# First-round layernorm before the MoE moved from the Vector to the Scalar engine, and the GRU weight split moved into the slot loop

A Trainium2 kernel in raw Bass, reviewed for correctness before it was run.

## The reference

~~~python
import numpy as np
import jax
import jax.numpy as jnp
def _softmax(x, axis=-1):
    return jax.nn.softmax(x, axis=axis)
def _gelu(x):
    return jax.nn.gelu(x, approximate=True)
def _silu(x):
    return jax.nn.silu(x)
def _sigmoid(x):
    return jax.nn.sigmoid(x)
def _layernorm(x, axis=-1, eps=1e-05):
    m = jnp.mean(x, axis=axis, keepdims=True)
    v = jnp.var(x, axis=axis, keepdims=True)
    return (x - m) / jnp.sqrt(v + eps)
def _scatter_add(tgt, idx, src, axis=0):
    return tgt.at[idx].add(src)
def _segment_sum(src, seg, n):
    return jax.ops.segment_sum(src, seg, n)
kernel_name = 'mk_xattn_ffn_d1_seqx_r8_fe9202'
def setup_inputs(seed: int=0):
    np.random.seed(seed)
    _w = jnp.asarray
    def _rec_inputs():
        import jax
        import jax.numpy as jnp
        _rk = jax.random.key(seed)
        x = -9.806e-05 + 1 * jax.random.normal(jax.random.fold_in(_rk, 1), (32, 128, 128), jnp.float32)
        _lenS = 128 - jax.random.randint(jax.random.fold_in(_rk, 7), (32,), 0, max(1, 128 // 4) + 1, jnp.int32)
        _lenS2 = 128 - jax.random.randint(jax.random.fold_in(_rk, 8), (32,), 0, max(1, 128 // 4) + 1, jnp.int32)
        _ctx_1024P = jax.random.normal(jax.random.fold_in(_rk, 11), (32, 16, 128), jnp.float32)
        _ctx_1024c = jax.random.dirichlet(jax.random.fold_in(_rk, 511), 0.3 * jnp.ones((16,), jnp.float32), (32, 128))
        _ctx_1024t = jnp.einsum('bsk,bkd->bsd', _ctx_1024c, _ctx_1024P)
        _ctx_1024t = _ctx_1024t * jax.lax.rsqrt(jnp.mean(jnp.square(_ctx_1024t)) + 1e-12) * 0.953939
        ctx_1024 = -1.52775e-05 + 0.999936 * (_ctx_1024t + 0.3 * jax.random.normal(jax.random.fold_in(_rk, 611), (32, 128, 128), jnp.float32))
        return (x, ctx_1024)
    x, ctx_1024 = _rec_inputs()
    def _L0_xattn_setup():
        import jax, jax.numpy as jnp
        import numpy as np
        D = 128
        NUM_ITERS = 3
        EPS = 1e-06
        SCALE = D ** (-0.5)
        def rmsnorm(x, w, eps=EPS):
            return x * jax.lax.rsqrt(jnp.mean(x * x, axis=-1, keepdims=True) + eps) * w
        def gru_cell(x, h, wih, whh, bih, bhh):
            gx = x @ wih.T + bih
            gh = h @ whh.T + bhh
            xr, xz, xn = jnp.split(gx, 3, axis=-1)
            hr, hz, hn = jnp.split(gh, 3, axis=-1)
            r = jax.nn.sigmoid(xr + hr)
            z = jax.nn.sigmoid(xz + hz)
            n = jnp.tanh(xn + r * hn)
            return (1.0 - z) * n + z * h
        key = jax.random.key(seed)
        ks = jax.random.split(key, 8)
        B, K, M, d = (8, 64, 512, D)
        w_std = d ** (-0.5)
        return {'slots': jax.random.normal(ks[0], (B, K, d), jnp.float32), 'P': jax.random.normal(ks[1], (B, M, d), jnp.float32), 'Wq': jax.random.normal(ks[2], (d, d), jnp.float32) * w_std, 'Wk': jax.random.normal(ks[3], (d, d), jnp.float32) * w_std, 'Wv': jax.random.normal(ks[4], (d, d), jnp.float32) * w_std, 'gru_wih': jax.random.normal(ks[5], (3 * d, d), jnp.float32) * w_std, 'gru_whh': jax.random.normal(ks[6], (3 * d, d), jnp.float32) * w_std, 'gru_bih': jnp.zeros((3 * d,), jnp.float32), 'gru_bhh': jnp.zeros((3 * d,), jnp.float32), 'slot_norm_w': jnp.ones((d,), jnp.float32), 'input_norm_w': jnp.ones((d,), jnp.float32)}
    _L0_xattn_all = _L0_xattn_setup()
    _L0_xattn_in = {k: v for k, v in _L0_xattn_all.items() if k in ('Wq', 'Wk', 'Wv', 'gru_wih', 'gru_whh', 'gru_bih', 'gru_bhh', 'slot_norm_w', 'input_norm_w')}
    del _L0_xattn_all
    def _L0_ffn_setup():
        import jax, jax.numpy as jnp
        import numpy as np
        B, S, D, F, E, K = (2, 256, 128, 512, 8, 2)
        key = jax.random.key(seed)
        ks = jax.random.split(key, 5)
        x = jax.random.normal(ks[0], (B, S, D), dtype=jnp.float32)
        Wg = jax.random.normal(ks[1], (D, E), dtype=jnp.float32) * 0.02
        W1 = jax.random.normal(ks[2], (E, D, F), dtype=jnp.float32) * 0.02
        b1 = jnp.zeros((E, F), dtype=jnp.float32)
        W2 = jax.random.normal(ks[3], (E, F, D), dtype=jnp.float32) * 0.02
        b2 = jnp.zeros((E, D), dtype=jnp.float32)
        return {'x': x, 'Wg': Wg, 'W1': W1, 'b1': b1, 'W2': W2, 'b2': b2}
    _L0_ffn_all = _L0_ffn_setup()
    _L0_ffn_in = {k: v for k, v in _L0_ffn_all.items() if k in ('Wg', 'W1', 'b1', 'W2', 'b2')}
    del _L0_ffn_all
    return {'x': x, 'ctx_1024': ctx_1024, 'L0_xattn_Wq': _L0_xattn_in['Wq'], 'L0_xattn_Wk': _L0_xattn_in['Wk'], 'L0_xattn_Wv': _L0_xattn_in['Wv'], 'L0_xattn_gru_wih': _L0_xattn_in['gru_wih'], 'L0_xattn_gru_whh': _L0_xattn_in['gru_whh'], 'L0_xattn_gru_bih': _L0_xattn_in['gru_bih'], 'L0_xattn_gru_bhh': _L0_xattn_in['gru_bhh'], 'L0_xattn_slot_norm_w': _L0_xattn_in['slot_norm_w'], 'L0_xattn_input_norm_w': _L0_xattn_in['input_norm_w'], 'L0_ffn_Wg': _L0_ffn_in['Wg'], 'L0_ffn_W1': _L0_ffn_in['W1'], 'L0_ffn_b1': _L0_ffn_in['b1'], 'L0_ffn_W2': _L0_ffn_in['W2'], 'L0_ffn_b2': _L0_ffn_in['b2']}
def reference(x, ctx_1024, L0_xattn_Wq, L0_xattn_Wk, L0_xattn_Wv, L0_xattn_gru_wih, L0_xattn_gru_whh, L0_xattn_gru_bih, L0_xattn_gru_bhh, L0_xattn_slot_norm_w, L0_xattn_input_norm_w, L0_ffn_Wg, L0_ffn_W1, L0_ffn_b1, L0_ffn_W2, L0_ffn_b2):
    import jax
    import jax.numpy as jnp
    def _L0_xattn_ref(slots, P, Wq, Wk, Wv, gru_wih, gru_whh, gru_bih, gru_bhh, slot_norm_w, input_norm_w):
        import jax, jax.numpy as jnp
        import numpy as np
        D = 128
        NUM_ITERS = 3
        EPS = 1e-06
        SCALE = D ** (-0.5)
        def rmsnorm(x, w, eps=EPS):
            return x * jax.lax.rsqrt(jnp.mean(x * x, axis=-1, keepdims=True) + eps) * w
        def gru_cell(x, h, wih, whh, bih, bhh):
            gx = x @ wih.T + bih
            gh = h @ whh.T + bhh
            xr, xz, xn = jnp.split(gx, 3, axis=-1)
            hr, hz, hn = jnp.split(gh, 3, axis=-1)
            r = jax.nn.sigmoid(xr + hr)
            z = jax.nn.sigmoid(xz + hz)
            n = jnp.tanh(xn + r * hn)
            return (1.0 - z) * n + z * h
        Pn = rmsnorm(P, input_norm_w)
        k_proj = Pn @ Wk.T
        v_proj = Pn @ Wv.T
        for _ in range(NUM_ITERS):
            sn = rmsnorm(slots, slot_norm_w)
            q_proj = sn @ Wq.T
            scores = jnp.einsum('bkd,bmd->bkm', q_proj, k_proj) * SCALE
            attn = jax.nn.softmax(scores, axis=-2)
            attn = attn / (jnp.sum(attn, axis=-1, keepdims=True) + EPS)
            updates = jnp.einsum('bkm,bmd->bkd', attn, v_proj)
            slots = gru_cell(updates, slots, gru_wih, gru_whh, gru_bih, gru_bhh)
        return slots
    def _L0_ffn_ref(x, Wg, W1, b1, W2, b2):
        import jax, jax.numpy as jnp
        import numpy as np
        B, S, D, F, E, K = (2, 256, 128, 512, 8, 2)
        b, s, d = x.shape
        e = Wg.shape[1]
        T = b * s
        C = 2 * K * T // e
        xt = x.reshape(T, d)
        logits = xt.astype(jnp.float32) @ Wg.astype(jnp.float32)
        gates = jax.nn.softmax(logits, axis=-1)
        idx1 = jnp.argmax(gates, axis=-1)
        mask1 = jax.nn.one_hot(idx1, e, dtype=gates.dtype)
        gate1 = jnp.sum(gates * mask1, axis=-1)
        logits2 = jnp.where(mask1 > 0, -jnp.inf, logits)
        idx2 = jnp.argmax(logits2, axis=-1)
        mask2 = jax.nn.one_hot(idx2, e, dtype=gates.dtype)
        gate2 = jnp.sum(gates * mask2, axis=-1)
        denom = gate1 + gate2 + 1e-09
        w1 = gate1 / denom
        w2 = gate2 / denom
        p1 = jnp.cumsum(mask1, axis=0) - mask1
        pos1 = jnp.sum(p1 * mask1, axis=-1).astype(jnp.int32)
        off = jnp.sum(mask1, axis=0)
        p2 = jnp.cumsum(mask2, axis=0) - mask2 + off[None, :]
        pos2 = jnp.sum(p2 * mask2, axis=-1).astype(jnp.int32)
        keep1 = (pos1 < C).astype(xt.dtype)
        keep2 = (pos2 < C).astype(xt.dtype)
        pos1 = jnp.clip(pos1, 0, C - 1)
        pos2 = jnp.clip(pos2, 0, C - 1)
        xe = jnp.zeros((e, C, d), dtype=xt.dtype)
        xe = xe.at[idx1, pos1].add(xt * keep1[:, None])
        xe = xe.at[idx2, pos2].add(xt * keep2[:, None])
        h = jax.nn.gelu(jnp.einsum('ecd,edf->ecf', xe, W1) + b1[:, None, :], approximate=False)
        ye = jnp.einsum('ecf,efd->ecd', h, W2) + b2[:, None, :]
        out = ye[idx1, pos1] * (w1 * keep1)[:, None] + ye[idx2, pos2] * (w2 * keep2)[:, None]
        return out.reshape(b, s, d)
    x = x + _L0_xattn_ref(_layernorm(x, axis=-1), ctx_1024, L0_xattn_Wq, L0_xattn_Wk, L0_xattn_Wv, L0_xattn_gru_wih, L0_xattn_gru_whh, L0_xattn_gru_bih, L0_xattn_gru_bhh, L0_xattn_slot_norm_w, L0_xattn_input_norm_w)
    x = x + _L0_ffn_ref(_layernorm(x, axis=-1), L0_ffn_Wg, L0_ffn_W1, L0_ffn_b1, L0_ffn_W2, L0_ffn_b2)
    return x
_drawn_inputs = setup_inputs
def setup_inputs(seed=0):
    import zlib
    import numpy as np
    out = dict(_drawn_inputs(seed))
    spreads = {'L0_xattn_gru_bih': (0.0, 0.1),
     'L0_xattn_gru_bhh': (0.0, 0.1),
     'L0_xattn_slot_norm_w': (1.0, 0.6),
     'L0_xattn_input_norm_w': (1.0, 0.2),
     'L0_ffn_b1': (0.0, 0.596),
     'L0_ffn_b2': (0.0, 0.1)}
    factors = {}
    for name, (base, spread) in spreads.items():
        noise = np.random.default_rng([zlib.crc32(name.encode()), seed]).standard_normal(out[name].shape)
        drawn = base * np.exp(spread * noise) if base else spread * noise
        out[name] = jnp.asarray(drawn.astype(out[name].dtype))
    for name, factor in factors.items():
        out[name] = (out[name] * factor).astype(out[name].dtype)
    return out
~~~

## The kernel before

This version passed the check below.

Parts that the change does not touch are left out, as marked.

~~~python
from contextlib import ExitStack
import concourse.bass as bass
from concourse import mybir
F32 = mybir.dt.float32
F32R = mybir.dt.float32r
BF16 = mybir.dt.bfloat16
U32 = mybir.dt.uint32
I32 = mybir.dt.int32
ALU = mybir.AluOpType
ACT = mybir.ActivationFunctionType
AX = mybir.AxisListType
P = 128
def xattn_moe_kernel(nc, x, ctx, proj, gru, columns, Wg, W1, b1, W2, b2, out):
    B, S, D = x.shape
    E, _, F = W1.shape
    TOP = 2
    T = B * S
    CAP = 2 * TOP * T // E
    NTOK = T // P
    GB = 4
    NG = B // GB
    LANES = 4
    ROUNDS = NG // LANES
    ITERS = 3
    GW = GB * S
    FC = F // P
    TILES = TOP * T // P + E - 1
    NJ = TILES + TILES % 2
    SCALE = float(D) ** -0.5
    LOG_P = P.bit_length() - 1
    INVALID = 16384.0
    ln_dram = nc.dram_tensor("ln_rows", [T, D], F32, kind="Internal").ap()
    y_dram = nc.dram_tensor("expert_rows", [TOP * T, D], F32, kind="Internal").ap()
    bias_dram = nc.dram_tensor("bias_parts", [3, E * D], BF16, kind="Internal").ap()
# ... lines 35 to 37 left out
    with ExitStack() as stack:
        def sb(name, shape, dt=F32):
            return stack.enter_context(nc.sbuf_tensor(name, shape, dt))
        def psum(name):
            return stack.enter_context(nc.psum_tensor(name, [P, 512], F32))
        def sem(name):
            return stack.enter_context(nc.semaphore(name))
# ... lines 45 to 58 left out
        WIH, WHH = 0, 1
# ... lines 60 to 74 left out
        hT = [sb(f"hT{l}", [P, GB, S]) for l in range(LANES)]
        work = [sb(f"work{l}", [P, GB, P]) for l in range(LANES)]
        prob = [sb(f"prob{l}", [P, GB, S]) for l in range(LANES)]
        tr = [sb(f"tr{l}", [P, GB, S]) for l in range(LANES)]
        tz = [sb(f"tz{l}", [P, GB, S]) for l in range(LANES)]
        hn = [sb(f"hn{l}", [P, GB, S]) for l in range(LANES)]
        kq = [sb(f"kq{l}", [P, GB, P]) for l in range(LANES)]
        v = [sb(f"v{l}", [P, GB, D + 1]) for l in range(LANES)]
        rms = [sb(f"rms{l}", [P, GB]) for l in range(LANES)]
        peak = [sb(f"peak{l}", [P, GB]) for l in range(LANES)]
        uT, h_hi, h_lo, u_hi, u_lo = (
            [sb(f"{name}{l}", [P, GB, S], dt) for l in range(2)] * 2
            for name, dt in (("uT", F32), ("h_hi", F32R), ("h_lo", F32R), ("u_hi", F32R), ("u_lo", F32R)))
        zsum = [sb(f"zsum{l}", [P, GB]) for l in range(LANES)]
        zinv = [sb(f"zinv{l}", [P, GB]) for l in range(LANES)]
        asum = [sb(f"asum{l}", [P, GB]) for l in range(LANES)]
        ainv = [sb(f"ainv{l}", [P, GB]) for l in range(LANES)]
        stats = [sb(f"stats{l}", [P, GB, 6]) for l in range(LANES)]
        moments = [sb(f"moments{l}", [P, GB, 2]) for l in range(LANES)]
        rstd = [sb(f"rstd{l}", [P, GB]) for l in range(LANES)]
        csum = [sb(f"csum{l}", [P, GB]) for l in range(LANES)]
        crms = [sb(f"crms{l}", [P, GB]) for l in range(LANES)]
        x2 = sb("x2", [P, NTOK, D])
        logits = sb("logits", [P, NTOK, E])
        top8 = sb("top8", [P, NTOK, E])
        top8_at = sb("top8_at", [P, NTOK, E], U32)
        NP = TOP * NTOK
        iota_i = sb("iota_i", [P, P], I32)
        iota_f = sb("iota_f", [P, P])
        iota_b = sb("iota_b", [P, P], BF16)
        row_i = sb("row_i", [P, 1], I32)
        row_f = sb("row_f", [P, 1])
        restart = sb("restart", [P, E, NTOK])
        at = sb("at", [P, TOP, NTOK])
        mask = sb("mask", [P, TOP, E, NTOK], BF16)
        either = sb("either", [P, E, NTOK], BF16)
        upto = sb("upto", [P, E, NTOK])
        place = sb("place", [P, E, NTOK])
        picked = sb("picked", [P, TOP, E, NTOK])
# ... lines 114 to 146 left out
        RB = 4
# ... lines 148 to 162 left out
        s_bpart, s_bstore, s_brow, s_bzero = (sem("bias_part"), sem("bias_parts_stored"),
                                             sem("bias_rows_loaded"), sem("bias_rows_zeroed"))
        s_iota, s_iotaf = sem("iotas"), sem("iotas_float")
        s_route, s_mask, s_count = sem("routing_step"), sem("mask"), sem("counts")
        s_hott, s_hot, s_hotv, s_far, s_intile, s_hotrow, s_hotuse, s_table, s_texp = (
            sem(n) for n in ("tile_one_hots", "tile_values", "row_values", "row_distances", "row_in_tile", "row_one_hots", "one_hots_used", "table", "tile_expert"))
        s_shift, s_gexp = sem("logits_shifted"), sem("gate_exps")
        s_gate = sem("gates_step")
        s_go = sem("rows_may_move")
        s_fcol, s_tcol = sem("from_column"), sem("to_column")
        s_rows = [sem(f"rows_gathered{b}") for b in range(RB)]
        s_back = [sem(f"rows_scattered{b}") for b in range(RB)]
        s_xp, s_xe, s_w1, s_hp, s_ge, s_yp, s_ye = (
            sem(n) for n in ("rows_turned", "rows_turned_copied", "w1_copied", "hidden_product", "hidden_gelu",
                             "out_product", "out_copied"))
        s_yload = [sem(f"y_loaded{l}") for l in range(LANES)]
        s_first, s_both, s_out = sem("first_choice_added"), sem("both_added"), sem("out_stored")
        s_xload, s_cload = lane_sems("x_loaded"), lane_sems("ctx_loaded")
        s_fst_ = lane_sems("ln_stored")
        s_csq, s_cms, s_crms, s_cn, s_cT, s_cTe, s_kq, s_kqe, s_v, s_ve = (
            sem(n) for n in ("ctx_squares", "ctx_mean_square", "ctx_rms", "ctx_normed", "ctx_turned",
                                   "ctx_turned_copied", "kq_product", "kq_copied", "v_product", "v_copied"))
        s_xst, s_xmo, s_xve, s_xrs, s_xn_, s_xT = (
            sem(n) for n in ("x_stats", "x_moments", "x_variance", "x_rstd", "x_normed", "x_turned"))
        s_h0, s_h = sem("h_started"), sem("h_updated")
        s_sq, s_ssq, s_ms, s_rms, s_sc, s_scs, s_scT = (
            sem(n) for n in ("h_squares", "h_square_sum", "h_mean_square", "h_rms", "scores",
                                   "scores_scaled", "scores_turned"))
        s_pk, s_sub, s_exp, s_zs, s_zi, s_at = (
            sem(n) for n in ("peak", "scores_shifted", "exp", "exp_sum", "exp_inverse", "attn"))
        s_ase, s_ai, s_u, s_un, s_uT, s_uTe = (
            sem(n) for n in ("attn_sum_copied", "attn_inverse", "update_product",
                                   "update_normed", "update_turned", "update_copied"))
        s_R, s_HN, s_Z, s_XN, s_tr, s_hn, s_tz = (
            sem(n) for n in ("r_product", "hn_product", "z_product", "xn_product", "r_tanh", "hn_copied",
                                   "z_tanh"))
        s_hhi, s_hlo, s_ulo = sem("h_high_part"), sem("h_low_part"), sem("update_low_part")
        s_rh, s_npre, s_n, s_hmn, s_zh = (
            sem(n) for n in ("r_times_hn", "n_sum", "n_tanh", "h_minus_n", "z_times"))
        s_hf, s_x2, s_fst, s_fmo, s_fve, s_frs, s_fln, s_fT, s_fTe, s_lg, s_lge, s_top, s_topi = (
            sem(n) for n in ("h_turned_back", "x2_ready", "x2_stats", "x2_moments", "x2_variance",
                                   "x2_rstd", "x2_normed", "ln_turned", "ln_turned_copied",
                                   "logits_product", "logits_copied", "top8_found", "top8_indexed"))
        def nth(l, n):
            return LANES * n + l + 1
        def wait_h(eng, l, n):
            if n % ITERS == 0:
                eng.wait_ge(s_h0, nth(l, n // ITERS))
            else:
                eng.wait_ge(s_h, nth(l, n - 1))
        ITER = ["score", "attend", "gates", "update"]
        CYCLE = len(ITER) * ITERS + 1
        LEAD_IN = 3
        SLOTS = LEAD_IN + CYCLE * ROUNDS + LANES
        def slots_of(r):
            start = LEAD_IN + CYCLE * r
            last = r == ROUNDS - 1
            yield "measure", 0, start - (7 if r else 3)
            yield "square", 0, start - (8 if r else 3)
            yield "context", 0, start - (3 if r else 2)
            yield "norm", 0, start - 2
            yield "project", 0, start - (2 if r else 1)
            yield "begin", 0, start - (1 if r else 2)
            for i in range(ITERS):
                for k, stage in enumerate(ITER):
                    yield stage, ITERS * r + i, start + len(ITER) * i + k
            yield "finish", 0, start + CYCLE - 1
            yield "weigh", 0, start + CYCLE - 1 + (0 if last else 2)
            yield "route", 0, start + CYCLE - 1 + (1 if last else 7)
            yield "choose", 0, start + CYCLE - 1 + (1 if last else 8)
        plan = {}
        for l in range(LANES):
            for r in range(ROUNDS):
                for stage, n, at_ in slots_of(r):
                    assert (l + at_, stage) not in plan
                    plan[l + at_, stage] = (l, r, n)
        def so_far(stage, slot):
            return sum(t <= slot and name == stage for t, name in plan)
        def at_slot(slot):
            return {stage: lrn for (t, stage), lrn in plan.items() if t == slot}
        def num(q, w):
# ... lines 244 to 249 left out
        LEAD = 4
# ... lines 251 to 268 left out
        def _(sp):
            sp.dma_start(proj_in[:, :, :], proj).then_inc(s_wload, 16)
            sp.dma_start(col_in[:, :], columns).then_inc(s_wload, 16)
            sp.dma_start(group(x2, 0), x_g[0]).then_inc(s_xload[0], 16)
            sp.dma_start(c_in[0][:, :, :], ctx_g[0]).then_inc(s_cload[0], 16)
            sp.dma_start(gru_in[:, :, :, :], gru).then_inc(s_gload, 16)
            for l in range(1, LANES):
                sp.dma_start(group(x2, l), x_g[l]).then_inc(s_xload[l], 16)
                sp.dma_start(c_in[l][:, :, :], ctx_g[l]).then_inc(s_cload[l], 16)
            sp.dma_start(wg_sb[:, :], Wg).then_inc(s_wmoe, 16)
# ... lines 279 to 288 left out
            for slot in range(SLOTS):
                now = at_slot(slot)
                if "route" in now:
                    l, r, _ = now["route"]
                    sp.wait_ge(s_fln, nth(l, r))
                    sp.dma_start(ln_g[LANES * r + l], work[l][:, :, :]).then_inc(s_fst_[l], 16)
                if "begin" in now:
                    l, r, _ = now["begin"]
                    if r + 1 < ROUNDS:
# ... lines 298 to 300 left out
                        sp.wait_ge(s_xst, nth(l, r))
                        sp.dma_start(group(x2, g), x_g[g]).then_inc(s_xload[l], 16)
            for b in range(RB):
                sp.wait_ge(s_back[b], 16 * len(range(b, TILES, RB)))
# ... lines 305 to 313 left out
            for k in range(NG):
                sp.wait_ge(s_both, k + 1)
                sp.dma_start(out_g[k], group(x2, k)).then_inc(s_out, 16)
                if k + LANES < NG:
                    load_results(k + LANES)
            sp.wait_ge(s_out, 16 * NG)
        @block.tensor
        def _(pe):
# ... lines 322 to 335 left out
            def turn_context(l, r):
                pe.wait_ge(s_cn, nth(l, r))
                if r:
                    pe.wait_ge(s_uTe, nth(l, ITERS * r - 1))
                turn(lane_bank[l], work[l]).then_inc(s_cT, 1)
            def turn_x(l, r):
                pe.wait_ge(s_xn_, nth(l, r))
                if r:
                    pe.wait_ge(s_x2, nth(l, r - 1))
                    turn(lane_bank[l], work[l]).then_inc(s_xT, 1)
                else:
                    if l:
                        pe.wait_ge(s_h0, l)
                    turn(bank_hn, uT[l]).then_inc(s_xT, 1)
            def project_kq(l, r, _):
                pe.wait_ge(s_cTe, nth(l, r))
                pe.wait_ge(s_we, 3)
                pe.matmul(lane_bank[l][:, :], wkq[:, :], prob[l][:, :, :], start=True, stop=True)\
                    .then_inc(s_kq, 1)
            for slot in range(SLOTS):
# ... lines 356 to 359 left out
                if finish:
                    l, r, _ = finish
                    pe.wait_ge(s_h, nth(l, ITERS * r + ITERS - 1))
                    if r + 1 < ROUNDS:
                        pe.wait_ge(s_ve, nth(l, r + 1))
# ... lines 365 to 367 left out
                if gates:
# ... lines 369 to 371 left out
                    if n == 0:
                        pe.wait_ge(s_we, 6)
                        pe.wait_ge(s_h0, LANES)
                    pe.wait_ge(s_hlo, nth(l, n))
# ... lines 376 to 396 left out
                if attend:
                    l, _, n = attend
                    pe.wait_ge(s_at, nth(l, n))
                    if so_far("gates", slot - 1):
                        pe.wait_ge(s_tz, so_far("gates", slot - 1))
                    for b in range(GB):
                        last = pe.matmul(product_of(l, b), prob[l][:, b, :], v[l][:, b, :], start=True, stop=True)
                    last.then_inc(s_u, 1)
                if score:
                    l, _, n = score
                    pe.wait_ge(s_scs, nth(l, n))
                    turn(lane_bank[l], work[l]).then_inc(s_scT, 1)
                if gates:
                    l, _, n = gates
# ... lines 411 to 419 left out
                if route:
                    l, r, _ = route
                    pe.wait_ge(s_fln, nth(l, r))
                    turn(lane_bank[l], work[l]).then_inc(s_fT, 1)
                if context and context[1]:
                    turn_context(*context[0:2])
# ... lines 426 to 434 left out
                if attend:
                    l, _, n = attend
                    pe.wait_ge(s_un, nth(l, n))
                    turn(lane_bank[l], work[l]).then_inc(s_uT, 1)
                if gates:
                    l, _, n = gates
                    pe.wait_ge(s_un, so_far("attend", slot))
                    if l or n:
                        pe.wait_ge(s_tz, nth(l, n) - 1)
# ... lines 444 to 515 left out
        def _(act):
# ... lines 517 to 519 left out
            def copy_x(l, r):
                act.wait_ge(s_xT, nth(l, r))
                act.activation(hT[l][:, :, :], (lane_bank[l] if r else bank_hn)[:, :], ACT.Copy).then_inc(s_h0, 1)
            def copy_kq(l, r, _):
                act.wait_ge(s_kq, nth(l, r))
                act.wait_ge(s_bcol, 3)
                act.activation(kq[l][:, :, :], lane_bank[l][:, :], ACT.Copy, scale=slot_scale[:, :])\
                    .then_inc(s_kqe, 1)
            for slot in range(SLOTS):
                now = at_slot(slot)
                score, attend, gates, update = (now.get(k) for k in ITER)
                gates_before = at_slot(slot - 1).get("gates")
                context, project, begin = now.get("context"), now.get("project"), now.get("begin")
                square, route = now.get("square"), now.get("route")
                if score:
                    l, r, n = score
                    wait_h(act, l, n)
                    if r and n == ITERS * r + 2:
                        act.wait_ge(s_fst_[l], 16 * r)
                    act.activation(work[l][:, :, :], hT[l][:, :, :], ACT.Square).then_inc(s_sq, 1)
                if gates_before:
                    l, _, n = gates_before
                    act.wait_ge(s_Z, nth(l, n))
                    act.activation(tz[l][:, :, :], bank_z[:, :], ACT.Tanh, bias=bias_rz[:, 1:2], scale=0.5)\
                        .then_inc(s_tz, 1)
                if attend:
                    l, _, n = attend
                    wait_h(act, l, n)
                    if nth(l, n) > 2:
                        act.wait_ge(s_Z, nth(l, n) - 2)
                    act.activation(h_hi[l][:, :, :], hT[l][:, :, :], ACT.Copy).then_inc(s_hhi, 1)
                if square:
                    l, r, _ = square
                    act.wait_ge(s_cload[l], 16 * (r + 1))
                    if l or r:
                        act.wait_ge(s_csq, nth(l, r) - 1)
                    for b in range(GB):
                        last = act.activation(unused[:, b, :], c_in[l][:, b, :], ACT.Square,
                                              accum_out=csum[l][:, b:b + 1])
                    last.then_inc(s_csq, 1)
                if project and not project[1]:
                    copy_kq(*project)
                if begin and not begin[1]:
                    copy_x(*begin[0:2])
                if context and not context[1]:
                    copy_context(*context[0:2])
                if update:
                    l, _, n = update
                    act.wait_ge(s_npre, nth(l, n))
                    act.activation(tr[l][:, :, :], tr[l][:, :, :], ACT.Tanh, bias=col_in[:, 2:3])\
                        .then_inc(s_n, 1)
                if project and project[1]:
                    copy_kq(*project)
                if gates:
                    l, _, n = gates
                    act.wait_ge(s_R, nth(l, n))
                    if n == 0:
                        act.wait_ge(s_bcol, 3)
                    act.activation(tr[l][:, :, :], bank_r[:, :], ACT.Tanh, bias=bias_rz[:, 0:1], scale=0.5)\
                        .then_inc(s_tr, 1)
                    act.wait_ge(s_HN, nth(l, n))
                    act.activation(hn[l][:, :, :], bank_hn[:, :], ACT.Identity, bias=bias_hn[:, :])\
                        .then_inc(s_hn, 1)
                if context and context[1]:
                    copy_context(*context[0:2])
                if begin and begin[1]:
                    copy_x(*begin[0:2])
                if project:
                    l, r, _ = project
                    act.wait_ge(s_v, nth(l, r))
                    act.activation(v[l][:, :, 0:D], lane_bank[l][:, :].rearrange("p (b d) -> p b d", b=GB), ACT.Copy)\
                        .then_inc(s_ve, 1)
                if route:
                    l, r, _ = route
                    act.wait_ge(s_fT, nth(l, r))
                    act.activation(prob[l][:, :, :], lane_bank[l][:, :], ACT.Copy).then_inc(s_fTe, 1)
                if attend:
                    l, _, n = attend
                    act.wait_ge(s_uT, nth(l, n))
                    act.activation(uT[l][:, :, :], lane_bank[l][:, :], ACT.Copy)
                    if nth(l, n) > 2:
# ... lines 601 to 610 left out
            for k in range(NP // 8):
                act.wait_ge(s_hott, k + 1)
                act.wait_ge(s_hotuse, k + 1)
                act.activation(hot_value[k % 2][:, :, NJ:2 * NJ], hot_tile[k % 2][:, :, :], ACT.Copy,
                               scale=row_f[:, :]).then_inc(s_hotv, 1)
            def copy_rows(q, w):
                act.wait_ge(s_xp, num(q, w) + 1)
                wait_pos(act, s_hp, num(q, w) - 1)
                act.activation(rowsT[w % 2][:, :], bank_rows[w % 2][:, 0:P], ACT.Copy).then_inc(s_xe, 1)
            def gelu(q, w):
                act.wait_ge(s_hp, num(q, w) + 1)
                wait_pos(act, s_yp, num(q, w) - 1)
                for c in range(FC):
                    last = act.activation(hiddenT[w % 2][:, c, :], bank_hid[w % 2][:, c * P:(c + 1) * P], ACT.Gelu,
                                          bias=w1_now[w % 2][:, F + c:F + c + 1])
                last.then_inc(s_ge, 1)
            copy_rows(0, 0)
# ... lines 628 to 633 left out
            run_tiles(act, act_step)
        @block.vector
        def _(dve):
            def spread(column):
                return column[:, :].unsqueeze(2).to_broadcast([P, GB, P])
            def bank3(bank):
                return bank[:, :].rearrange("p (b s) -> p b s", b=GB)
            def first3(l):
                return lane_bank[l][:, 0:3 * (D + 1)].rearrange("p (b d) -> p b d", b=3)
            dve.wait_ge(s_wload, 32)
            dve.tensor_tensor(bias_rz[:, :], col_in[:, 0:2], col_in[:, 3:5], ALU.add).then_inc(s_we, 1)
            dve.wait_ge(s_we, 1)
            dve.tensor_scalar(bias_rz[:, :], bias_rz[:, :], 0.5, None, ALU.mult).then_inc(s_bcol, 1)
            dve.tensor_scalar(bias_hn[:, :], col_in[:, 5:6], 0.5, None, ALU.mult).then_inc(s_bcol, 1)
            dve.tensor_scalar(slot_scale[:, :], col_in[:, 6:7], SCALE, None, ALU.mult).then_inc(s_bcol, 1)
            dve.tensor_scalar(wvT[:, :], proj_in[:, 2, :], col_in[:, 7:8], None, ALU.mult).then_inc(s_we, 1)
            dve.wait_ge(s_wp, 1)
            dve.tensor_scalar(wkq[:, :], bank_r[:, 0:P], col_in[:, 7:8], None, ALU.mult).then_inc(s_we, 1)
            dve.wait_ge(s_gload, 16)
            dve.tensor_scalar(gru_in[:, WHH, 2, :], gru_in[:, WHH, 2, :], 0.5, None, ALU.mult).then_inc(s_we, 1)
            dve.wait_ge(s_we, 4)
            dve.tensor_copy(gru_hi[:, :, :, :], gru_in[:, :, :, :]).then_inc(s_we, 1)
            dve.wait_ge(s_we, 5)
            dve.tensor_tensor(gru_lo[:, :, :, :], gru_in[:, :, :, :], gru_hi[:, :, :, :].bitcast(F32),
                              ALU.subtract).then_inc(s_we, 1)
            def bias_parts():
                dve.wait_ge(s_bload, 16)
                dve.tensor_copy(b_parts[:, 0, :], b_in[:, :]).then_inc(s_bpart, 1)
                dve.wait_ge(s_bpart, 1)
                dve.tensor_tensor(b_rest[:, 0, :], b_in[:, :], b_parts[:, 0, :], ALU.subtract).then_inc(s_bpart, 1)
                dve.wait_ge(s_bpart, 2)
                dve.tensor_copy(b_parts[:, 1, :], b_rest[:, 0, :]).then_inc(s_bpart, 1)
                dve.wait_ge(s_bpart, 3)
                dve.tensor_tensor(b_rest[:, 1, :], b_rest[:, 0, :], b_parts[:, 1, :], ALU.subtract)\
                    .then_inc(s_bpart, 1)
                dve.wait_ge(s_bpart, 4)
                dve.tensor_copy(b_parts[:, 2, :], b_rest[:, 1, :]).then_inc(s_bpart, 1)
            def moments_of(g, l, times, st, mo, ve):
                for b in range(GB):
                    last = dve.bn_stats(stats[l][:, b, :], x2[:, GB * g + b, :])
                last.then_inc(st, 1)
                dve.wait_ge(st, times)
                for b in range(GB):
                    last = dve.bn_aggr(moments[l][:, b, :], stats[l][:, b, :])
                last.then_inc(mo, 1)
                dve.wait_ge(mo, times)
                dve.tensor_scalar(rstd[l][:, :], moments[l][:, :, 1], 1e-5, None, ALU.add).then_inc(ve, 1)
            def normed(g, l, to, done):
                for b in range(GB):
                    last = dve.tensor_scalar(to[:, b, :], x2[:, GB * g + b, :], moments[l][:, b, 0:1],
                                             rstd[l][:, b:b + 1], ALU.subtract, ALU.mult)
                last.then_inc(done, 1)
            def norm_x2(l, r, _):
                dve.wait_ge(s_frs, nth(l, r))
                dve.wait_ge(s_uT, nth(l, ITERS * (r + 1) + (-1 if r + 1 == ROUNDS else 1)))
                normed(LANES * r + l, l, work[l], s_fln)
            def mean_square(l, r, _):
                dve.wait_ge(s_csq, nth(l, r))
                dve.tensor_scalar(crms[l][:, :], csum[l][:, :], 1.0 / D, 1e-6, ALU.mult, ALU.add)\
                    .then_inc(s_cms, 1)
            def measure_x(l, r, _):
                dve.wait_ge(s_xload[l], 16 * (r + 1))
                moments_of(LANES * r + l, l, nth(l, r), s_xst, s_xmo, s_xve)
            def norm_x(l, r, _):
                dve.wait_ge(s_xrs, nth(l, r))
                if r:
                    dve.wait_ge(s_cT, nth(l, r))
                elif l >= 2:
                    dve.wait_ge(s_xT, l - 1)
                normed(LANES * r + l, l, work[l] if r else uT[l], s_xn_)
            def choose_experts(l, r, _):
                g = LANES * r + l
                dve.wait_ge(s_lg, nth(l, r))
                dve.tensor_copy(group(logits, g),
                                lane_bank[l][:, 0:GB * E].rearrange("p (b e) -> p b e", b=GB))\
                    .then_inc(s_lge, 1)
                dve.wait_ge(s_lge, nth(l, r))
                for b in range(GB):
                    last = dve.max(top8[:, GB * g + b, :], logits[:, GB * g + b, :])
                last.then_inc(s_top, 1)
                dve.wait_ge(s_top, nth(l, r))
                for b in range(GB):
                    last = dve.max_index(top8_at[:, GB * g + b, :], top8[:, GB * g + b, :],
                                         logits[:, GB * g + b, :])
                last.then_inc(s_topi, 1)
            for slot in range(SLOTS):
                now = at_slot(slot)
                score, attend, update = now.get("score"), now.get("attend"), now.get("update")
                measure, square, context = now.get("measure"), now.get("square"), now.get("context")
                norm, finish, weigh = now.get("norm"), now.get("finish"), now.get("weigh")
                route, choose = now.get("route"), now.get("choose")
                if slot == 6:
                    bias_parts()
                if attend:
                    l, _, n = attend
                    dve.wait_ge(s_exp, nth(l, n))
                    dve.tensor_reduce(zsum[l][:, :], prob[l][:, :, :], AX.X, ALU.add).then_inc(s_zs, 1)
                    dve.wait_ge(s_zs, nth(l, n))
                    dve.reciprocal(zinv[l][:, :], zsum[l][:, :]).then_inc(s_zi, 1)
                if finish:
                    l, r, _ = finish
                    xg = group(x2, LANES * r + l)
                    dve.wait_ge(s_hf, nth(l, r))
                    dve.tensor_tensor(xg, bank3(lane_bank[l]), xg, ALU.add).then_inc(s_x2, 1)
                if update:
                    l, _, n = update
                    dve.wait_ge(s_tr, nth(l, n))
                    dve.wait_ge(s_hn, nth(l, n))
                    dve.scalar_tensor_tensor(tr[l][:, :, :], tr[l][:, :, :], 1.0, hn[l][:, :, :],
                                             ALU.add, ALU.mult).then_inc(s_rh, 1)
                if score:
                    l, _, n = score
                    dve.wait_ge(s_ssq, nth(l, n))
                    dve.tensor_scalar(rms[l][:, :], lane_bank[l][:, 0:GB], 1.0 / D, 1e-6, ALU.mult, ALU.add)\
                        .then_inc(s_ms, 1)
                if update:
                    l, _, n = update
                    dve.wait_ge(s_rh, nth(l, n))
                    dve.wait_ge(s_XN, nth(l, n))
                    dve.tensor_tensor(tr[l][:, :, :], tr[l][:, :, :], bank3(bank_xn), ALU.add)\
                        .then_inc(s_npre, 1)
                if context:
                    l, r, _ = context
                    dve.wait_ge(s_crms, nth(l, r))
                    dve.tensor_tensor(work[l][:, :, :], c_in[l][:, :, :], spread(crms[l]), ALU.mult)\
                        .then_inc(s_cn, 1)
                if norm and not norm[1]:
                    norm_x(*norm)
                if measure:
                    measure_x(*measure)
                if square:
                    mean_square(*square)
                if choose and choose[1] + 1 < ROUNDS:
                    choose_experts(*choose)
                if route:
                    norm_x2(*route)
                if weigh:
                    l, r, _ = weigh
                    dve.wait_ge(s_x2, nth(l, r))
                    moments_of(LANES * r + l, l, nth(l, r), s_fst, s_fmo, s_fve)
                if score:
                    l, _, n = score
                    dve.wait_ge(s_sc, nth(l, n))
                    dve.wait_ge(s_rms, nth(l, n))
                    dve.tensor_tensor(work[l][:, :, :], bank3(lane_bank[l]), spread(rms[l]), ALU.mult)\
                        .then_inc(s_scs, 1)
                if attend:
                    l, _, n = attend
                    dve.wait_ge(s_u, nth(l, n))
                    dve.tensor_scalar(asum[l][:, 0:3], first3(l)[:, :, D], 1e-6, None, ALU.add)
                    dve.tensor_scalar(asum[l][:, 3:4], product_of(l, 3)[:, D:D + 1], 1e-6, None, ALU.add)\
                        .then_inc(s_ase, 1)
                    dve.wait_ge(s_ase, nth(l, n))
                    dve.reciprocal(ainv[l][:, :], asum[l][:, :]).then_inc(s_ai, 1)
                    dve.wait_ge(s_ai, nth(l, n))
                    dve.tensor_tensor(work[l][:, 0:3, :], first3(l)[:, :, 0:D],
                                      ainv[l][:, 0:3].unsqueeze(2).to_broadcast([P, 3, D]), ALU.mult)
                    dve.tensor_scalar(work[l][:, 3, :], product_of(l, 3)[:, 0:D], ainv[l][:, 3:4], None, ALU.mult)\
                        .then_inc(s_un, 1)
                if score:
# ... lines 794 to 796 left out
                    dve.wait_ge(s_pk, nth(l, n))
                    dve.tensor_tensor(prob[l][:, :, :], bank3(lane_bank[l]), spread(peak[l]), ALU.subtract)\
                        .then_inc(s_sub, 1)
                if update:
# ... lines 801 to 803 left out
                    dve.scalar_tensor_tensor(hn[l][:, :, :], tz[l][:, :, :], 1.0, hn[l][:, :, :],
                                             ALU.add, ALU.mult).then_inc(s_zh, 1)
                    dve.wait_ge(s_zh, nth(l, n))
                    dve.scalar_tensor_tensor(hT[l][:, :, :], hn[l][:, :, :], 0.5, tr[l][:, :, :],
                                             ALU.mult, ALU.add).then_inc(s_h, 1)
                if norm and norm[1]:
                    norm_x(*norm)
# ... lines 811 to 830 left out
            dve.tensor_tensor(exps[:, :, :], logits[:, :, :], top8[:, :, 0:1].to_broadcast([P, NTOK, E]),
                              ALU.subtract).then_inc(s_shift, 1)
            dve.tensor_tensor(exp2[:, :], top8[:, :, 1], top8[:, :, 0], ALU.subtract).then_inc(s_shift, 1)
            def places(to, running, bank):
                in_tile_count = bank[:, 0:E * NTOK].rearrange("p (e t) -> p e t", e=E)
# ... lines 836 to 860 left out
            with dve.Fori(0, NP // 16) as q:
                for b in range(2):
# ... lines 863 to 871 left out
                    dve.tensor_tensor(hot_value[b][:, :, 0:NJ], hot_tile[b][:, :, :],
                                      iota_b[:, bass.ds(16 * q + 8 * b + 1, 8)].unsqueeze(2)
                                      .to_broadcast([P, 8, NJ]), ALU.mult).then_inc(s_hot, 1)
            dve.tensor_tensor(ended[:, :, :], tile_end[0:1, :].unsqueeze(1).to_broadcast([1, NJ, E]),
                              iota_f[0:1, 0:NJ].unsqueeze(2).to_broadcast([1, NJ, E]), ALU.is_le)\
# ... lines 877 to 941 left out
            for k in range(NG):
                dve.wait_ge(s_yload[k % LANES], 32 * (k // LANES + 1))
                for c, y in enumerate((v[k % LANES], c_in[k % LANES])):
                    if c:
                        dve.wait_ge(s_first, k + 1)
                    for b in range(GB):
                        t = GB * k + b
                        last = dve.scalar_tensor_tensor(x2[:, t, :], y[:, b, 0:D], gate[c][:, t:t + 1], x2[:, t, :],
                                                        ALU.mult, ALU.add)
                    last.then_inc(s_both if c else s_first, 1)
        @block.gpsimd
        def _(pool):
# ... lines 954 to 978 left out
            for slot in range(SLOTS):
# ... lines 980 to 1000 left out
                if "attend" in now:
                    l, _, n = now["attend"]
                    pool.wait_ge(s_hhi, nth(l, n))
                    pool.tensor_tensor(h_lo[l][:, :, :], hT[l][:, :, :], h_hi[l][:, :, :].bitcast(F32),
                                       ALU.subtract).then_inc(s_hlo, 1)
                    pool.wait_ge(s_uTe, nth(l, n))
                    pool.tensor_tensor(u_lo[l][:, :, :], uT[l][:, :, :], u_hi[l][:, :, :].bitcast(F32),
                                       ALU.subtract).then_inc(s_ulo, 1)
                if "weigh" in now:
                    l, r, _ = now["weigh"]
# ... lines 1011 to 1019 left out
            for l in range(LANES):
                pool.wait_ge(s_fst_[l], 16 * ROUNDS)
            def gather(q, w):
                pool.wait_ge(s_fcol, num(q, w) + 1)
# ... lines 1024 to 1043 left out
def kernel(**inputs):
# ... lines 1045 to 1051 left out
    D = w["Wq"].shape[0]
# ... lines 1053 to 1062 left out
    for name, a in laid_out.items():
        a = _np.ascontiguousarray(a)
        arrays[f"in_{name}"] = a
        args.append(nc.dram_tensor(f"in_{name}", a.shape, _mybir.dt.from_np(a.dtype), kind="ExternalInput").ap())
    out = nc.dram_tensor("out_0", tuple(inputs["x"].shape), F32, kind="ExternalOutput").ap()
# ... lines 1068 to 1071 left out
~~~

## The change

The change takes load off the Vector engine. For every round but the last, the Vector engine now only forms `shift = -mean * rstd`, and the Scalar engine writes the normed rows with one `Identity` activation per block, using `rstd` as scale and `shift` as bias. The last round keeps the Vector path. The high/low split of the GRU weights is deferred to slot 3, so the first context and x work is not queued behind the GRU weight load.

~~~diff
--- before.py
+++ after.py
@@ -91,8 +91,9 @@
         ainv = [sb(f"ainv{l}", [P, GB]) for l in range(LANES)]
         stats = [sb(f"stats{l}", [P, GB, 6]) for l in range(LANES)]
         moments = [sb(f"moments{l}", [P, GB, 2]) for l in range(LANES)]
         rstd = [sb(f"rstd{l}", [P, GB]) for l in range(LANES)]
+        shift = [sb(f"shift{l}", [P, GB]) for l in range(LANES)]
         csum = [sb(f"csum{l}", [P, GB]) for l in range(LANES)]
         crms = [sb(f"crms{l}", [P, GB]) for l in range(LANES)]
         x2 = sb("x2", [P, NTOK, D])
         logits = sb("logits", [P, NTOK, E])
@@ -195,8 +196,9 @@
                                    "update_normed", "update_turned", "update_copied"))
         s_R, s_HN, s_Z, s_XN, s_tr, s_hn, s_tz = (
             sem(n) for n in ("r_product", "hn_product", "z_product", "xn_product", "r_tanh", "hn_copied",
                                    "z_tanh"))
+        s_fsh = sem("x2_shift")
         s_hhi, s_hlo, s_ulo = sem("h_high_part"), sem("h_low_part"), sem("update_low_part")
         s_rh, s_npre, s_n, s_hmn, s_zh = (
             sem(n) for n in ("r_times_hn", "n_sum", "n_tanh", "h_minus_n", "z_times"))
         s_hf, s_x2, s_fst, s_fmo, s_fve, s_frs, s_fln, s_fT, s_fTe, s_lg, s_lge, s_top, s_topi = (
@@ -556,8 +558,16 @@
                     for b in range(GB):
                         last = act.activation(unused[:, b, :], c_in[l][:, b, :], ACT.Square,
                                               accum_out=csum[l][:, b:b + 1])
                     last.then_inc(s_csq, 1)
+                if route and route[1] + 1 < ROUNDS:
+                    l, r, _ = route
+                    act.wait_ge(s_fsh, nth(l, r))
+                    act.wait_ge(s_uT, nth(l, ITERS * (r + 1) + 1))
+                    for b in range(GB):
+                        last = act.activation(work[l][:, b, :], x2[:, GB * (LANES * r + l) + b, :], ACT.Identity,
+                                              bias=shift[l][:, b:b + 1], scale=rstd[l][:, b:b + 1])
+                    last.then_inc(s_fln, 1)
                 if project and not project[1]:
                     copy_kq(*project)
                 if begin and not begin[1]:
                     copy_x(*begin[0:2])
@@ -648,15 +658,16 @@
             dve.tensor_scalar(slot_scale[:, :], col_in[:, 6:7], SCALE, None, ALU.mult).then_inc(s_bcol, 1)
             dve.tensor_scalar(wvT[:, :], proj_in[:, 2, :], col_in[:, 7:8], None, ALU.mult).then_inc(s_we, 1)
             dve.wait_ge(s_wp, 1)
             dve.tensor_scalar(wkq[:, :], bank_r[:, 0:P], col_in[:, 7:8], None, ALU.mult).then_inc(s_we, 1)
-            dve.wait_ge(s_gload, 16)
-            dve.tensor_scalar(gru_in[:, WHH, 2, :], gru_in[:, WHH, 2, :], 0.5, None, ALU.mult).then_inc(s_we, 1)
-            dve.wait_ge(s_we, 4)
-            dve.tensor_copy(gru_hi[:, :, :, :], gru_in[:, :, :, :]).then_inc(s_we, 1)
-            dve.wait_ge(s_we, 5)
-            dve.tensor_tensor(gru_lo[:, :, :, :], gru_in[:, :, :, :], gru_hi[:, :, :, :].bitcast(F32),
-                              ALU.subtract).then_inc(s_we, 1)
+            def gru_parts():
+                dve.wait_ge(s_gload, 16)
+                dve.tensor_scalar(gru_in[:, WHH, 2, :], gru_in[:, WHH, 2, :], 0.5, None, ALU.mult).then_inc(s_we, 1)
+                dve.wait_ge(s_we, 4)
+                dve.tensor_copy(gru_hi[:, :, :, :], gru_in[:, :, :, :]).then_inc(s_we, 1)
+                dve.wait_ge(s_we, 5)
+                dve.tensor_tensor(gru_lo[:, :, :, :], gru_in[:, :, :, :], gru_hi[:, :, :, :].bitcast(F32),
+                                  ALU.subtract).then_inc(s_we, 1)
             def bias_parts():
                 dve.wait_ge(s_bload, 16)
                 dve.tensor_copy(b_parts[:, 0, :], b_in[:, :]).then_inc(s_bpart, 1)
                 dve.wait_ge(s_bpart, 1)
@@ -684,9 +695,9 @@
                                              rstd[l][:, b:b + 1], ALU.subtract, ALU.mult)
                 last.then_inc(done, 1)
             def norm_x2(l, r, _):
                 dve.wait_ge(s_frs, nth(l, r))
-                dve.wait_ge(s_uT, nth(l, ITERS * (r + 1) + (-1 if r + 1 == ROUNDS else 1)))
+                dve.wait_ge(s_uT, nth(l, ITERS * (r + 1) - 1))
                 normed(LANES * r + l, l, work[l], s_fln)
             def mean_square(l, r, _):
                 dve.wait_ge(s_csq, nth(l, r))
                 dve.tensor_scalar(crms[l][:, :], csum[l][:, :], 1.0 / D, 1e-6, ALU.mult, ALU.add)\
@@ -721,8 +732,10 @@
                 score, attend, update = now.get("score"), now.get("attend"), now.get("update")
                 measure, square, context = now.get("measure"), now.get("square"), now.get("context")
                 norm, finish, weigh = now.get("norm"), now.get("finish"), now.get("weigh")
                 route, choose = now.get("route"), now.get("choose")
+                if slot == 3:
+                    gru_parts()
                 if slot == 6:
                     bias_parts()
                 if attend:
                     l, _, n = attend
@@ -764,10 +777,15 @@
                 if square:
                     mean_square(*square)
                 if choose and choose[1] + 1 < ROUNDS:
                     choose_experts(*choose)
-                if route:
+                if route and route[1] + 1 == ROUNDS:
                     norm_x2(*route)
+                elif route:
+                    l, r, _ = route
+                    dve.wait_ge(s_frs, nth(l, r))
+                    dve.scalar_tensor_tensor(shift[l][:, :], moments[l][:, :, 0], -1.0, rstd[l][:, :],
+                                             ALU.mult, ALU.mult).then_inc(s_fsh, 1)
                 if weigh:
                     l, r, _ = weigh
                     dve.wait_ge(s_x2, nth(l, r))
                     moments_of(LANES * r + l, l, nth(l, r), s_fst, s_fmo, s_fve)
~~~

## The check

The check is the build for the chip, then a run in the instruction-level simulator with its race detector on. The run must end, and the outputs must be finite and agree with the reference within bounds. The ways it can end:

A. it passes
B. a data race: two accesses to the same memory (SBUF, PSUM or DRAM) that nothing orders, a PSUM bank conflict among them
C. a semaphore race: a wait that different increments can meet, or an increment or clear that is not ordered with a wait and can change what the wait sees
D. deadlock or hang: instructions wait on each other for ever, whether the build finds the cycle, the simulator stops, or the run times out
E. NaN or inf turns up in an output or on the way
F. wrong values: finite, but they differ from the reference by more than the check allows
G. a read of memory that was never written or still holds another tile's data, or an access out of bounds
H. the build refuses the kernel: no space, an operand or instruction that the hardware rules do not allow, or a check of the builder such as low-precision accumulation
I. the chip stops the program with an error

## The review, before the run

Sizes: LANES=4, ROUNDS=2, ITERS=3, CYCLE=13. For round 0, weigh is at slot 17+l, route at 22+l and choose at 23+l. In round 1, attend n=4 is at 21+l, score n=5 at 24+l, gates n=5 at 26+l, weigh at 28+l and route at 29+l.

**`s_fln`, now raised by two engines (least trusted place).** ACT gives counts 1..4 in slots 22..25, and DVE gives 5..8 from slot 29. A DVE increment that overtook ACT's fourth would satisfy the wrong wait. Before slot 29, DVE runs the lane 0 update at slot 27 and waits `s_tr` for n=5. ACT raises that in slot 26, after its slot 25 route. ACT completes in order, so count 5 follows count 4.

**Deadlock around the new ACT wait.** ACT stops at `act.wait_ge(s_fsh, nth(l, r))` until DVE reaches route in the same slot.
- Before route, DVE needs `s_exp`, `s_tr` and `s_hn`, which the visible order places in ACT's previous slot. `s_ssq` follows from `s_sq`, raised at the top of ACT's slot.
- `s_XN` belongs to the previous slot's gates. `s_frs` comes from weigh, five slots earlier.
- For choose, DVE needs `s_lg`, which needs `s_fTe` from ACT's previous slot. PE's choose code is not shown. It must already precede the score turn, because `s_scs` is issued by DVE after choose and the old version ran.
- Context, norm, measure, square and finish do not fall in slots 22..25.

No cycle appears. The added `s_uT` wait, 17+l, was already met by ACT's own copy in slot 21+l.

**`work[l]`.** DVE writes it in attend n=4 (`s_un`), PE turns it (`s_uT`), and ACT waits for `s_uT` before overwriting. PE and SP read the normed rows behind `s_fln`. ACT's next Square at slot 24+l follows its own `s_fT` wait and `act.wait_ge(s_fst_[l], 16 * r)`, so both readers have finished. DVE's later write comes behind `s_sc`, downstream of that Square.

**`x2`.** DVE's residual add raises `s_x2`, and weigh waits on it before `s_fsh` is raised, so ACT reads finished rows. Loads for round 1 go to other groups. The final adds come after stores, gathers and experts.

**`moments`, `rstd`, `shift`.** Round 1's measure (9+l) and norm (14+l) precede weigh of round 0 (17+l), and nothing rewrites these before route. DVE waits `s_frs` before reading `rstd`, and ACT inherits that order through `s_fsh`. The next rewrite is at 28+l, after DVE's slot 27+l wait on an ACT `s_tr` from slot 26+l. `shift[l]` is written once per lane, before its only read.

**`s_fsh` count.** Four DVE increments in lane order against waits 1..4.

**GRU split.** `s_we` still counts 1, 2, 3 in the preamble and 4, 5, 6 in `gru_parts`. Project needs 3. The first gates at slot 5 wait for 6, and slot 3 comes earlier. Nothing DVE does in slots 0..2 reads the GRU weights, and SP issues the GRU load without waiting on this work. The in-place halving is still followed by a wait for 4.

**`lane_bank[l]`.** The route turn follows ACT's `uT` copy in ACT program order, which is tighter than before.

**Last round.** `ITERS * (r + 1) - 1` is 5, as before.

**Operands and space.** `moments[l][:, :, 0]`, `rstd` and `shift` are all [P, 4] with a common start partition. `Identity` with a column bias and `Copy` with a column scale are already used, and the ScalarE page of the Trainium skill allows both as per-partition operands. Added SBUF is 64 bytes of data per partition, plus one semaphore.

**Numerics.** `x*rstd - mean*rstd` equals the old form up to fp32 rounding. A flipped expert choice among 4096 tokens is very unlikely at that size.

Chances: A 87%, B 3%, C 3%, D 3%, E 0.5%, F 1.5%, G 0.5%, H 1%, I 0.5%.

Forecast: A

## The result

The version passed the check.

## Which parts matter

Each of these was run through the same check:

- the change without its part at lines 560 to 560 (from `if project and not project[1]:`) of the kernel before: deadlocked ("DeadlockException: Deadlock detected! / simulate(): machine quiescent with 41 timeline(s) still parked — deadlock: /   core 0 I-1226: parked on DeviceAcquire { device: Engine { engine: PE, component: WAIT_STAGE }, role: OTHER, parts: DeviceParts { mask: 65535, mode: 0 } }")
- the change without its part at lines 688 to 688 (from `dve.wait_ge(s_uT, nth(l, ITERS * (r + 1) + (-1 if r + 1 == ROUNDS else`) of the kernel before: passed the check

## Why

**Each normed group still has one producer.** In round 0 the rows in `work[l]` now come from ACT, and in the last round from DVE's `norm_x2`. The conditions `route[1] + 1 < ROUNDS` on ACT and `route[1] + 1 == ROUNDS` on DVE are complementary. `s_fln` therefore gets 1 to 4 from ACT (slots 22 to 25) and 5 to 8 from DVE (slot 29 on).

The run without the ACT part shows what it carries. It deadlocked, and the timeline that the message names was parked on PE's wait stage. By the code, DVE's round 0 route branch then raises only `s_fsh`, and nothing in round 0 raises `s_fln`.
- In slot 22, PE reaches `pe.wait_ge(s_fln, nth(l, r))`, needs 1 and stops. SP waits on the same count.
- ACT in that slot stops at `act.wait_ge(s_fT, nth(l, r))`, which only PE's route turn, after PE's wait, can satisfy.
- The next `s_fln` increments are DVE's, in slot 29. Before that, in slot 23, DVE must pass choose's `dve.wait_ge(s_lg, nth(l, r))`, whose product depends on the same turn.

The message gives no semaphore name, so this reading rests on the code.

**The two producers cannot swap counts.** Before slot 29, DVE's update in slot 27 waits for the `s_tr` that ACT raises in slot 26. ACT gets there only after its slot 25 `s_fT` wait. PE raises that `s_fT` only after seeing `s_fln` at 4. Count 5 thus always follows count 4.

**ACT's wait on DVE makes no cycle.** ACT waits in slot 22+l for `s_fsh`. DVE raises it in its route branch after `dve.wait_ge(s_frs, nth(l, r))`. What DVE needs from ACT before that branch comes, as far as the printed lines show, from earlier slots or from the top of ACT's slot, where Square stands ahead of the new wait. Had the new block been placed above Square, DVE's `s_ssq` wait, which stands before its route branch, would have needed a Square behind ACT's own wait (not run).

**`work[l]` is free when ACT writes it.** `act.wait_ge(s_uT, nth(l, ITERS * (r + 1) + 1))` asks for 17+l, the turn that read the previous contents. ACT already waited for the same count in slot 21+l, so this line looks redundant, though leaving it out was not run. The next Square on that lane, in slot 24+l, comes after ACT's `s_fT` wait and after `act.wait_ge(s_fst_[l], 16 * r)`, so PE and SP have finished reading.

**The norm inputs are complete.** `s_x2` precedes weigh, weigh precedes `s_frs`, and `s_frs` precedes `s_fsh`. ACT therefore sees finished `x2`, `rstd` and `shift`. The sign holds: `x * rstd + (-mean * rstd)` is the old `(x - mean) * rstd`.

**The GRU split is early enough.** `s_we` reaches 3 in the preamble and 6 in `gru_parts`, at the top of DVE's slot 3. PE's first gates is in slot 5 and waits for 6. From slot 6 it would have been too late. In slot 5, PE's gates wait for `s_we` stands before the attend product that raises `s_u`. DVE's slot 5 attend waits for that `s_u` before reaching slot 6. This was not run.

**The `norm_x2` wait is only tidying.** With the old expression kept, the version passed. `norm_x2` now runs only in the last round, where both forms give 5.

**Not settled.** No run separates the placement of `gru_parts`, the `s_uT` wait or the mixed use of `s_fln`. The lines that raise `s_lg`, `s_ssq`, `s_exp` and `s_XN` are not shown. Nothing measures the time gained.

## On a chip

A simulator pass does not show that ScalarE's rounding on silicon leaves every top-two expert choice unchanged. The ScalarE page of the Trainium skill says scale and bias are applied as one fused multiply-add with a single rounding, while the old form subtracted and then multiplied; nothing shown compares the two on a chip. Whether the move saves time there is also unshown.

## The review in hindsight

The forecast was right. The deciding step was the trace of `s_fln` as a semaphore raised by two engines, with counts 1 to 4 from ACT and 5 to 8 from DVE, together with the slot-by-slot check that ACT's wait on `s_fsh` closes no cycle. The run without the ACT part agrees: those four increments are what PE's route waits need. "Last round. `ITERS * (r + 1) - 1` is 5, as before." was also borne out, since keeping the old expression passed.

One argument could have been firmer. "ACT completes in order, so count 5 follows count 4." leans on engine order. The code gives an explicit chain: ACT's slot 25 wait on `s_fT` can be met only after PE has seen `s_fln` at 4, and ACT's slot 26 `s_tr`, which DVE needs, comes behind that wait. The conclusion is the same.

## What to carry to other kernels

When work moves from one engine to another for only some rounds, check that each round has exactly one producer of the completion count. Here, leaving out the new producer deadlocked the machine, with a timeline parked on PE's wait stage. Where two engines raise one semaphore, look for a wait chain that puts the last increment of the first before the first increment of the second. A wait expression whose remaining callers all take one branch can be simplified without effect, as the run with the old expression showed.
